# A change to a kernel

A Trainium2 kernel in raw Bass for eight cores. Each change is traced through the code before it is run; then its result is given, and at the end why.

## The inputs

From the reference program:

~~~python
kernel_name = 'mk_prb_d1_jaxref_2048_74f4a0'
def setup_inputs(seed: int = 0):
    np.random.seed(seed)
    _w = jnp.asarray
    def _L0_attn_setup():
        import jax, jax.numpy as jnp
        import numpy as np
        EPS = 1.1920929e-07
        def _rms(x):
            return x * jax.lax.rsqrt(jnp.mean(x * x, axis=-1, keepdims=True) + EPS)
        key = jax.random.key(seed)
        k0, k1, k2, k3 = jax.random.split(key, 4)
        B, S, D, DFF = (4, 2048, 2048, 8192)
        x = jax.random.normal(k0, (B, S, D), dtype=jnp.float32)
        w_qkv = jax.random.normal(k1, (3 * D, D), dtype=jnp.float32) * 0.02
        w_swiglu = jax.random.normal(k2, (2 * DFF, D), dtype=jnp.float32) * 0.02
        w_out = jax.random.normal(k3, (D, DFF), dtype=jnp.float32) * 0.02
        return {'x': x, 'w_qkv': w_qkv, 'w_swiglu': w_swiglu, 'w_out': w_out}
    _L0_attn_in = _L0_attn_setup()
    def _L0_ffn_setup():
        import jax, jax.numpy as jnp
        import numpy as np
        HIDDEN = 2048
        INTER = 8192
        SCALE = 64.0
        def fwht(x):
            orig_shape = x.shape
            n = orig_shape[-1]
            x = x.reshape(-1, n)
            h = 1
            while h < n:
                x = x.reshape(-1, n // (2 * h), 2, h)
                a, b = (x[:, :, 0, :], x[:, :, 1, :])
                x = jnp.stack([a + b, a - b], axis=2).reshape(-1, n)
                h *= 2
            return (x / jnp.sqrt(jnp.asarray(n, x.dtype))).reshape(orig_shape)
        key = jax.random.key(seed)
        ks = jax.random.split(key, 8)
        inp = jax.random.normal(ks[0], (4, 2048, HIDDEN), dtype=jnp.float32)
        SU_ug = jnp.where(jax.random.bernoulli(ks[1], 0.5, (HIDDEN,)), 1.0, -1.0).astype(jnp.float32)
        SU_dp = jnp.where(jax.random.bernoulli(ks[2], 0.5, (INTER,)), 1.0, -1.0).astype(jnp.float32)
        Wscale_ug = jax.random.uniform(ks[3], (2 * INTER,), jnp.float32, 0.5, 1.5)
        Wscale_dp = jax.random.uniform(ks[4], (HIDDEN,), jnp.float32, 0.5, 1.5)
        W_up = jax.random.normal(ks[5], (INTER, HIDDEN), dtype=jnp.float32) * 0.02
        W_gate = jax.random.normal(ks[6], (INTER, HIDDEN), dtype=jnp.float32) * 0.02
        W_down = jax.random.normal(ks[7], (HIDDEN, INTER), dtype=jnp.float32) * 0.02
        return {'input': inp, 'SU_ug': SU_ug, 'SU_dp': SU_dp, 'Wscale_ug': Wscale_ug, 'Wscale_dp': Wscale_dp, 'W_up': W_up, 'W_gate': W_gate, 'W_down': W_down}
    _L0_ffn_in = _L0_ffn_setup()
    _d = {
        "L0_attn_x": _L0_attn_in["x"],
        "L0_attn_w_qkv": _L0_attn_in["w_qkv"],
        "L0_attn_w_swiglu": _L0_attn_in["w_swiglu"],
        "L0_attn_w_out": _L0_attn_in["w_out"],
        "L0_ffn_SU_ug": _L0_ffn_in["SU_ug"],
        "L0_ffn_SU_dp": _L0_ffn_in["SU_dp"],
        "L0_ffn_Wscale_ug": _L0_ffn_in["Wscale_ug"],
        "L0_ffn_Wscale_dp": _L0_ffn_in["Wscale_dp"],
        "L0_ffn_W_up": _L0_ffn_in["W_up"],
        "L0_ffn_W_gate": _L0_ffn_in["W_gate"],
        "L0_ffn_W_down": _L0_ffn_in["W_down"],
    }
    _x0 = _d["L0_attn_x"]
    _d["L0_attn_x"] = jax.random.normal(jax.random.fold_in(jax.random.key(seed), 1), (2, 8192, 2048), dtype=_x0.dtype)
    del _x0
    return _d
~~~

## The kernel

This version passes the check below. Parts that the changes do not touch are left out, as marked.

~~~python
import numpy as np
import ml_dtypes
import concourse.bass as bass
import concourse.mybir as mybir
from contextlib import ExitStack
from concourse.bass_utils import run_bass_kernel_spmd
F32 = mybir.dt.float32
BF16 = mybir.dt.bfloat16
AF = mybir.ActivationFunctionType
ALU = mybir.AluOpType
D = 2048
T = 2048
NT = 4
TTK = 512
KCH = 16
NB = 48
NO = 16
# ... lines 18 to 27 left out
class Prog:
    def __init__(self, nc, es):
# ... lines 30 to 42 left out
        self.wdT = ap("wdT", [128, 128, 1024], F32, kind=inp)
# ... lines 44 to 52 left out
        self.xq_sp = ap("xq_sp", [NT, 128, KCH, TTK], BF16, kind=mid)
# ... lines 54 to 56 left out
        self.res_sp = ap("res_sp", [16, 128, T], F32, kind=mid)
        self.proj_sp = ap("proj_sp", [16, 128, T], F32, kind=mid)
        self.wdm_sp = ap("wdm_sp", [16, 128, 64 * 128], F32, kind=mid)
# ... lines 60 to 64 left out
        self.cmsk = sb("cmsk", [128, 4], F32)
# ... lines 66 to 73 left out
        self.bank = [es.enter_context(nc.psum_tensor(f"bank{i}", [128, TTK], F32)) for i in range(8)]
    def place(self, name, off, shape, dt):
        return self.nc.alloc_sbuf_tensor_at(name, shape, dt, offset=self.base + int(off))
    def at(self, name, kb, shape, dt):
        return self.place(name, (128 + kb) * KB, shape, dt)
    def sem(self, name):
        return self.es.enter_context(self.nc.semaphore(name))
    def sems(self, name, n):
        return [self.sem(f"{name}{i}") for i in range(n)]
    def w0(self, kc, c0, n):
        a = c0 // 512 * 8192 + kc * 512 + c0 % 512
        return self.big[:, a:a + n]
# ... lines 86 to 91 stand in the diff
        s = g.sem
        self.c_in = g.sems("f_c_in", 8)
        self.on_dv = s("f_on_dv")
        self.c_dv = s("f_c_dv")
        self.w_in = g.sems("f_w_in", 8)
        self.fm_in, self.tm_in = g.sems("f_fm_in", 5), g.sems("f_tm_in", 2)
# ... lines 98 to 103 stand in the diff
        self.os_dv, self.os_ac, self.ov_dv = s("o_os_dv"), s("o_os_ac"), s("o_ov_dv")
        self.odg_dv, self.ob_pe, self.ob_ac, self.os_st = s("o_dg_dv"), s("o_b_pe"), s("o_b_ac"), s("o_s_st")
        self.oxq_dv, self.oxq_st = s("o_xq_dv"), s("o_xq_st")
        self.rx_in, self.rx_dv, self.rx_st = g.sems("o_rx_in", 2), s("o_rx_dv"), g.sems("o_rx_st", 2)
        at = g.at
        self.xt = [at(f"f_xt{i}", 4 * i, [128, D], BF16) for i in range(2)]
        self.bco = at("f_bco", 8, [128, 512], F32)
        self.ot = [at(f"f_ot{i}", 10 + 2 * i, [128, TTK], F32) for i in range(2)]
        self.odg = at("f_odg", 10, [128, 640], F32)
        self.eye = at("f_eye", 14, [128, 128], F32)
        self.dg = at("f_dg", 14.5, [128, 128], F32)
        self.ones = at("f_ones", 15, [128, 128], F32)
# ... lines 116 to 118 left out
        self.xc = [at(f"f_xc{i}", 32 + 4 * i, [128, D], BF16) for i in range(5)]
        self.w = [at(f"f_w{i}", 52 + 4 * i, [128, D], BF16) for i in range(3)]
        self.wv = [at(f"f_wv{i}", 64 + 2 * i, [128, TTK], F32) for i in range(2)]
        self.rx = [at(f"f_rx{i}", 68 + 2 * i, [128, TTK], F32) for i in range(2)]
        self.junk = at("f_junk", 72, [128, TTK], BF16)
        self.smt = at("f_smt", 73, [128, 64], F32)
        self.bn = at("f_bn", 73.25, [128, 48], F32)
        self.os = at("f_os", 73.5, [128, 16], F32)
        self.xo = at("f_xo", 74, [128, D], BF16)
        self.tu = at("f_tu", 74, [128, 64], F32)
        self.tg = at("f_tg", 74.25, [128, 64], F32)
        self.td = at("f_td", 74.5, [128, 16], F32)
# ... lines 131 to 152 stand in the diff
                q.wait_ge(self.st_dv, 4 * (b - 1))
            q.dma_start(out=self.xt[b % 2][:, :], in_=g.xf_tm[b]).then_inc(self.tm_in[b % 2], 16)
        def weight(i):
            half, c = divmod(i, 4)
            q.dma_start(out=g.big[:, 8192 * i:8192 * i + 8192], in_=g.wqkvT[1 + half, c]
                        ).then_inc(self.w_in[i], 16)
        tm(0)
        fm(0)
# ... lines 161 to 185 stand in the diff
    def sync(self, s):
        g = self.g
        def rx_load(o, i):
            n = 4 * o + i
            if n >= 2:
                s.wait_ge(self.rx_st[n % 2], 16 * (n // 2))
            s.dma_start(out=self.rx[n % 2][:, :], in_=g.xo_fm[o][:, 512 * i:512 * i + 512]
                        ).then_inc(self.rx_in[n % 2], 16)
        s.dma_start(out=self.eye[:, :], in_=g.eye[:, :]).then_inc(self.c_in[7], 16)
        s.dma_start(out=g.h128sb[:, :], in_=g.h128in[:, :]).then_inc(self.c_in[0], 16)
        s.dma_start(out=g.cmsk[:, :], in_=g.cmask[:, :]).then_inc(self.c_in[1], 16)
        s.dma_start(out=self.sudp[:, :], in_=g.su_dp2[:, :]).then_inc(self.c_in[2], 16)
        s.dma_start(out=g.suug[:, :], in_=g.su_ug2[:, :]).then_inc(self.c_in[3], 16)
# ... lines 199 to 275 stand in the diff
            s.wait_ge(self.st_dv, 4 * b + 3)
            s.activation(self.sm(b, 4), self.sm(b, 2), AF.Ln).then_inc(self.sm_ac, 1)
            s.wait_ge(self.sm_ac, 2 * b + 1)
            s.activation(self.sm(b, 5), self.sm(b, 4), AF.Exp, scale=-0.5).then_inc(self.sm_ac, 1)
        def own_scale(o):
            a = 5 * o
            s.wait_ge(self.os_dv, 4 * (o + 1))
            s.activation(self.os[:, 4:5], self.os[:, 2:3], AF.Ln).then_inc(self.os_ac, 1)
            s.activation(self.os[:, 5:6], self.os[:, 3:4], AF.Ln).then_inc(self.os_ac, 1)
            s.wait_ge(self.os_ac, a + 2)
# ... lines 286 to 310 stand in the diff
            s.activation(self.sm(b, 11), self.sm(b, 10), AF.Ln, scale=1.0 / D,
                         bias=self.sm(b, 3)).then_inc(self.sg_ac, 1)
# ... lines 313 to 327 stand in the diff
                    s.wait_ge(self.rx_dv, 8 * o)
                s.copy(self.bco[:, :], self.ps_b[:, :]).then_inc(self.ob_ac, 1)
# ... lines 330 to 332 left out
                s.copy(self.s0[:, :], self.ps_b[:, 0:128]).then_inc(self.ob_ac, 1)
    def vector(self, v):
        g = self.g
        def stats(b):
            v.wait_ge(self.tm_in[b % 2], 16 * (b // 2 + 1))
            for c in range(4):
                m = v.bn_stats(self.bn[:, 6 * c:6 * c + 6], self.xt[b % 2][:, 512 * c:512 * c + 512])
            m.then_inc(self.st_dv, 1)
            v.wait_ge(self.st_dv, 4 * b + 1)
            v.bn_aggr(self.sm(b, 0, 2), self.bn[:, 0:24]).then_inc(self.st_dv, 1)
            v.wait_ge(self.st_dv, 4 * b + 2)
            v.tensor_scalar(self.sm(b, 2), self.sm(b, 1), 1.0 + EPS_RMS, EPS_RMS * EPS_LN,
                            ALU.mult, ALU.add).then_inc(self.st_dv, 1)
            v.wait_ge(self.st_dv, 4 * b + 3)
            v.tensor_single_scalar(self.sm(b, 3), self.sm(b, 2), EPS_RMS, ALU.mult
                                   ).then_inc(self.st_dv, 1)
            if b >= 1:
                v.wait_ge(self.mb_pe, b)
            v.tensor_scalar_mul(self.dg[:, :], self.eye[:, :], self.sm(b, 0)).then_inc(self.dg_dv, 1)
        def centre(b):
# ... lines 353 to 359 stand in the diff
            for c in range(4):
                m = v.bn_stats(self.bn[:, 24 + 6 * c:30 + 6 * c], self.xo[:, 512 * c:512 * c + 512])
            m.then_inc(self.os_dv, 1)
            v.wait_ge(self.os_dv, 4 * o + 1)
            v.bn_aggr(self.os[:, 0:2], self.bn[:, 24:48]).then_inc(self.os_dv, 1)
            v.wait_ge(self.os_dv, 4 * o + 2)
            v.tensor_scalar(self.os[:, 2:3], self.os[:, 1:2], 1.0 + EPS_RMS, EPS_RMS * EPS_LN,
                            ALU.mult, ALU.add).then_inc(self.os_dv, 1)
            v.tensor_single_scalar(self.os[:, 3:4], self.os[:, 1:2], EPS_LN, ALU.add
                                   ).then_inc(self.os_dv, 1)
        def own_rows(o):
            v.wait_ge(self.os_ac, 5 * (o + 1))
            v.tensor_mul(self.os[:, 7:8], self.os[:, 0:1], self.os[:, 6:7]).then_inc(self.ov_dv, 1)
            v.tensor_single_scalar(self.os[:, 8:9], self.os[:, 11:12], 1.0, ALU.add
                                   ).then_inc(self.ov_dv, 1)
            v.tensor_mul(self.os[:, 9:10], self.os[:, 0:1], self.os[:, 11:12]).then_inc(self.ov_dv, 1)
# ... lines 376 to 378 left out
            for r in range(5):
                v.tensor_scalar_mul(self.odg[:, 128 * r:128 * r + 128], self.eye[:, :],
                                    self.os[:, 6 + r:7 + r]).then_inc(self.odg_dv, 1)
        def bcast(r):
            return self.bco[:, 128 * r:128 * r + 128].unsqueeze(1).to_broadcast([128, 4, 128])
        def own_xq(o):
            v.wait_ge(self.ofm_in, 16 * (o + 1))
            v.wait_ge(self.ob_ac, 2 * (o + 1))
            for i in range(4):
# ... lines 388 to 390 left out
                v.tensor_mul(t, x, bcast(0)).then_inc(self.oxq_dv, 1)
                v.wait_ge(self.oxq_dv, 2 * n + 1)
                v.tensor_sub(x, t, bcast(1)).then_inc(self.oxq_dv, 1)
        def own_res(o, i):
            n = 4 * o + i
            v.wait_ge(self.rx_in[n % 2], 16 * (n // 2 + 1))
            x = self.rx[n % 2][:, :].rearrange("p (k t) -> p k t", k=4)
            v.tensor_mul(x, x, bcast(2)).then_inc(self.rx_dv, 1)
            v.wait_ge(self.rx_dv, 2 * n + 1)
            v.tensor_sub(x, x, bcast(3)).then_inc(self.rx_dv, 1)
        def consts():
            v.memset(g.onesm[:, :], 1.0)
            v.memset(g.onesf[:, :], 1.0)
            v.memset(g.eps[:, 0:1], EPS_RMS)
            v.memset(g.eps[:, 1:2], 1e-6)
            v.wait_ge(self.c_in[4], 16)
            v.tensor_single_scalar(g.combu[:, :], self.tu[:, :], 64.0, ALU.mult).then_inc(self.c_dv, 1)
            v.wait_ge(self.c_in[2], 16)
            v.wait_ge(self.c_dv, 1)
            v.tensor_mul(g.combu[:, :], g.combu[:, :], self.sudp[:, :]).then_inc(self.c_dv, 1)
            v.wait_ge(self.c_in[5], 16)
            v.tensor_single_scalar(g.combg[:, :], self.tg[:, :], 64.0, ALU.mult).then_inc(self.c_dv, 1)
            v.wait_ge(self.c_in[6], 16)
# ... lines 414 to 423 stand in the diff
                                   ).then_inc(self.v_dv, 1)
            v.wait_ge(self.v_dv, n + 1)
            acc = self.acc_kv[:, 512 * c:512 * c + 512]
            if b == 0:
                v.tensor_copy(acc, self.wv[n % 2][:, :]).then_inc(self.a_dv, 1)
            else:
                v.tensor_add(acc, acc, self.wv[n % 2][:, :]).then_inc(self.a_dv, 1)
        def weights(b):
            if b == 0:
                v.tensor_copy(self.acc_w[:, :], self.w[0][:, :]).then_inc(self.aw_dv, 1)
            else:
                v.tensor_add(self.acc_w[:, :], self.acc_w[:, :], self.w[b % 3][:, :]
                             ).then_inc(self.aw_dv, 1)
        v.memset(self.ones[:, :], 1.0).then_inc(self.on_dv, 1)
        v.wait_ge(self.c_in[7], 16)
# ... lines 439 to 448 stand in the diff
                centre(b + 1)
            if first is not None:
# ... lines 451 to 465 stand in the diff
    return 32 * t + 16 + j
def gq(t, j):
# ... lines 468 to 470 left out
class Own:
    def __init__(self, g, f):
        self.g, self.f = g, f
        s = g.sem
        self.xq_in = g.sems("w_xq_in", 4)
        self.wq_in = g.sems("w_wq_in", 4)
        self.c_pe, self.cp_ac, self.sq_ac = s("w_c_pe"), s("w_cp_ac"), s("w_sq_ac")
# ... lines 478 to 481 left out
        self.r_st, self.r_in = g.sems("w_r_st", 2), s("w_r_in")
        self.z_dv, self.z_ac, self.y_dv, self.y_st = s("w_z_dv"), s("w_z_ac"), s("w_y_dv"), g.sems("w_y_st", 2)
        at = g.at
        self.slot = [at(f"w_slot{i}", 16 * i, [128, KCH * TTK], BF16) for i in range(2)]
        self.kb = at("w_kb", 32, [128, KCH * TTK], BF16)
# ... lines 487 to 498 left out
        self.ps_v = [g.bank[4], g.bank[5], g.bank[2]]
# ... lines 500 to 514 left out
    def sync(self, s):
        g, f = self.g, self.f
        def tile(t, dst, sem):
            s.dma_start(out=dst[:, :], in_=g.xq_sp[t].rearrange("p k t -> p (k t)")).then_inc(sem, 16)
# ... lines 519 to 522 left out
        s.wait_ge(f.oxq_st, 16 * NO)
        s.wait_ge(f.rx_st[0], 16 * 2 * NO)
        s.wait_ge(f.rx_st[1], 16 * 2 * NO)
        s.wait_ge(f.st_dv, 4 * NB)
        s.wait_ge(f.cen_dv, NB)
# ... lines 528 to 558 left out
    def tensor(self, pe):
        g, f = self.g, self.f
        def sums(n):
            j = n % KCH
            pe.wait_ge(self.sq_ac, n + 1)
# ... lines 564 to 567 left out
        def carries():
            pe.wait_ge(f.aw_dv, NB)
            pe.wait_ge(f.a_dv, 4 * NB)
# ... lines 571 to 574 left out
        def normed(n, w, x, bank):
            if n >= 3:
                pe.wait_ge(self.cp_ac, n - 2)
                pe.wait_ge(self.sq_ac, n - 2)
# ... lines 579 to 624 left out
    def sigma(self, s, i):
# ... lines 626 to 628 left out
        s.activation(self.sig[:, :], self.ps_s[:, :], AF.Ln, scale=1.0 / D,
                     bias=self.g.eps[:, 0:1]).then_inc(self.sg_ac, 1)
# ... lines 631 to 635 left out
    def scalar(self, s):
# ... lines 637 to 643 left out
        def ratio(t, j):
# ... lines 645 to 649 left out
            s.activation(self.wc[n % 2][:, :], self.wc[n % 2][:, :], AF.Ln,
                         bias=self.g.eps[:, 1:2]).then_inc(self.rc_ac, 1)
# ... lines 652 to 654 left out
        def weight(t, j):
            n = 16 * t + j
            s.wait_ge(self.ks_dv, n + 1)
            s.activation(self.sl(self.kb, j), self.tmp[n % 2][:, :], AF.Exp).then_inc(self.x_ac, 1)
        for t in range(NT):
            for j in range(KCH):
# ... lines 661 to 663 left out
                else:
                    s.wait_ge(f.v_pe, 4 * NB)
# ... lines 666 to 714 left out
    def vector(self, v):
        g = self.g
        def scaled(t, j):
# ... lines 718 to 723 left out
            v.tensor_mul(self.tmp[n % 2][:, :], self.sl(self.kb, j), self.sig[:, :]).then_inc(self.ks_dv, 1)
        def value(t, j):
            n = 16 * t + j
            v.wait_ge(self.x_ac, n + 1)
            v.wait_ge(self.c_pe, gv(t, j) + 1)
            if n >= 8:
                v.wait_ge(self.sc_dv, 2 * (n - 7))
            v.tensor_mul(self.sl(self.wvr, n % 8), self.ps_v[n % 3][:, :], self.sl(self.kb, j)
                         ).then_inc(self.wv_dv, 1)
# ... lines 733 to 768 left out
        for t in range(1, NT):
            for j in range(8):
                self.query(v, t - 1, 2 * j)
                self.query(v, t - 1, 2 * j + 1)
                self.result(v, t - 1, 2 * j)
# ... lines 774 to 780 stand in the diff
def unit_done(n):
    m = n - WO
    if not 0 <= m < 3 * NPIECE or m % 3 == 0:
        return None
    return 2 * (m // 3) + m % 3 - 1
def xh_at(n, late):
    m = n - XO - late
    return m // 3 if m % 3 == 0 and 0 <= m < 3 * NXH else None
def slot_of(n):
    r, m = divmod(n, 192)
# ... lines 791 to 793 left out
class Ffn:
    def __init__(self, g, own):
# ... lines 796 to 798 left out
        self.w_in = g.sems("ff_w_in", RING)
        self.f_pe = s("ff_f_pe")
        self.sg_ac, self.mid_dv = s("ff_sg_ac"), s("ff_mid_dv")
# ... lines 802 to 815 stand in the diff
        self.ps_o = [g.bank[0], g.bank[1]]
        self.ps_h = [g.bank[3], g.bank[6]]
    def mid(self, k, t):
        return self.g.big[:, k * 1024 + t * TTK:k * 1024 + (t + 1) * TTK]
    def actt(self, k, t):
        return self.own.slot[1 - t][:, k * TTK:(k + 1) * TTK]
    @staticmethod
    def nmid(st, p, t):
        return 128 * (st // 2) + 2 * p + t
    @staticmethod
    def nout(st, oc, t):
        return 32 * (st // 2) + 2 * oc + t
    def gpsimd(self, q):
        g, own = self.g, self.own
        q.wait_ge(own.r_dv, 64)
        for n in range(NSLOT):
            st, h, i = slot_of(n)
            if n >= RING:
                q.wait_ge(self.f_pe, 2 * (n - RING + 1))
            if st in (0, 2):
                src = g.wswT[i]
            elif st in (4, 6):
                src = g.wugT[i]
            elif st in (1, 3):
# ... lines 840 to 846 stand in the diff
        g, own = self.g, self.own
        def act_load(src, h):
            for t in range(2):
                s.dma_start(out=own.slot[1 - t][:, :], in_=src[2 * h + t]).then_inc(self.act_in, 16)
        def base_load(m):
# ... lines 852 to 855 left out
            src = g.res_sp if st < 4 else g.proj_sp
            s.dma_start(out=self.ob[t][:, :], in_=src[oc][:, tt * TTK:(tt + 1) * TTK]).then_inc(self.b_in[t], 16)
        def store(m):
            st, oc, t = 2 * (m // 32) + 1, (m % 32) // 2, m % 2
            tt = 2 * (m // 32 % 2) + t
            s.wait_ge(self.ob_dv, m + 1)
# ... lines 862 to 871 stand in the diff
                s.wait_ge(self.xh_pe, 2 * x)
            s.dma_start(out=self.wb[0][:, :].rearrange("p (k t) -> p k t", k=KCH),
                        in_=g.xq_sp[tt][:, :, 64 * pc:64 * pc + 64]).then_inc(self.xh_in, 16)
            if x >= 2:
                s.wait_ge(self.xh_dv, 11 * (x - 2) + 3)
# ... lines 877 to 879 left out
        for n in range(NSLOT):
# ... lines 881 to 888 left out
            if x is not None and x + 1 < NXH:
                xh_load(x + 1)
            x = xh_at(n, 3)
            if x is not None:
                s.wait_ge(self.xh_dv, 11 * (x + 1))
# ... lines 894 to 902 stand in the diff
                    if st == 1:
                        act_load(g.y_sp, 1)
                    else:
                        s.wait_ge(self.xh_st, 16 * NXH)
# ... lines 907 to 909 left out
            if st % 2 == 1 and i % 4 == 3:
                oc = i // 4
                for t in range(2):
                    store(self.nout(st, oc, t))
# ... lines 914 to 938 stand in the diff
        g, own = self.g, self.own
        for n in range(NSLOT):
            st, h, i = slot_of(n)
            w = self.ring[n % RING]
            if i == 0 and st % 2 == 0 and st > 0:
                pe.wait_ge(self.act_in, 32 * (st // 2))
            pe.wait_ge(self.w_in[n % RING], 16 * (n // RING + 1))
            wk = lambda kc: w[:, kc * 128:(kc + 1) * 128]
# ... lines 947 to 973 left out
            if x is not None:
                pe.wait_ge(self.xh_dv, 11 * x + 1)
                if x == 0:
                    pe.wait_ge(own.sg_ac, 16)
                for c in range(2):
                    pe.matmul(self.ps_h[c][:, :], g.h128sb[:, :], self.wb[0][:, c * TTK:(c + 1) * TTK],
                              start=True, stop=True).then_inc(self.xh_pe, 1)
            u = unit_done(n - 1) if n >= 1 else None
            if u is not None and u >= NPIECE:
                k = u - NPIECE
                pe.wait_ge(self.wd_dv, 6 * (u + 1))
                if k >= 1:
                    pe.wait_ge(self.wd_ac, 2 * k)
                for c in range(2):
                    pe.matmul(self.ps_h[c][:, :], g.h128sb[:, :], self.wb[k % 2][:, c * TTK:(c + 1) * TTK],
# ... lines 989 to 994 stand in the diff
                own.sigma(s, 7)
            if st % 2 == 0 and i % 2 == 1:
                p = i // 2
                for t in range(2):
# ... lines 999 to 1004 left out
                    else:
                        s.activation(self.sg[t][:, :], self.ps_g[t][:, :], AF.Silu,
                                     scale=g.combg[:, p:p + 1]).then_inc(self.sg_ac, 1)
            if 1 <= n < 17:
                own.act_sigmoid(s, 48 + n - 1)
# ... lines 1010 to 1021 stand in the diff
            u, r = divmod(o, 6)
            s, d = divmod(r, 2)
            first = self.wx[2 * (u % 2)]
            other = self.wx[2 * (u % 2) + 1] if u < NPIECE else self.wx[1]
            src = other if s == 1 else first
            dst = first if s == 1 else other
            if s == 2 and u >= NPIECE:
                dst = self.wb[u % 2]
                if u < NPIECE + 2:
                    v.wait_ge(self.wm_st[1], 16 * 64)
                else:
                    v.wait_ge(self.wd_pe, 2 * (u - NPIECE - 1))
            if r == 0 and 2 <= u <= NPIECE + 1:
                v.wait_ge(self.wm_st[u % 2 if u < NPIECE else 0], 16 * (min(u, NPIECE) // 2))
            width = 128 * 2 ** s
            i3 = src[:, :].rearrange("p (b two w) -> p b two w", two=2, w=width)
            o3 = dst[:, :].rearrange("p (b two w) -> p b two w", two=2, w=width)
            if o == 0:
                v.wait_ge(self.xh_dv, 11 * NXH)
            if r == 0:
                v.wait_ge(self.wd_in[u % 2], 16 * (u // 2 + 1))
            if o >= 1:
                v.wait_ge(self.wd_dv, o - d)
            if d == 0:
                v.tensor_add(o3[:, :, 0, :], i3[:, :, 0, :], i3[:, :, 1, :]).then_inc(self.wd_dv, 1)
            else:
                v.tensor_sub(o3[:, :, 1, :], i3[:, :, 0, :], i3[:, :, 1, :]).then_inc(self.wd_dv, 1)
        def xh_scale(x):
            v.wait_ge(self.xh_in, 32 * (x + 1))
            w = self.wb[0][:, :].rearrange("p (k t) -> p k t", k=KCH)
            v.tensor_mul(w, w, g.suug[:, :].unsqueeze(2).to_broadcast([128, KCH, 64])
                         ).then_inc(self.xh_dv, 1)
        def xh_leave(x, c):
            v.wait_ge(self.xh_pe, 2 * x + c + 1)
            s0 = self.s0[:, 64 * (x % 2):64 * (x % 2) + 64].unsqueeze(1).to_broadcast([128, 8, 64])
            v.tensor_mul(self.wx[0][:, c * TTK:(c + 1) * TTK].rearrange("p (k t) -> p k t", k=8),
                         self.ps_h[c][:, :].rearrange("p (k t) -> p k t", k=8), s0
                         ).then_inc(self.xh_dv, 1)
        def xh_stage(x, r):
            src = self.wx[r % 2]
            dst = self.wb[1] if r == 3 else self.wx[1 - r % 2]
            if r == 3 and x >= 1:
                v.wait_ge(self.xh_st, 16 * x)
            i3 = src[:, :].rearrange("p (b two w) -> p b two w", two=2, w=64 * 2 ** r)
            o3 = dst[:, :].rearrange("p (b two w) -> p b two w", two=2, w=64 * 2 ** r)
            v.wait_ge(self.xh_dv, 11 * x + 3 + 2 * r)
            v.tensor_add(o3[:, :, 0, :], i3[:, :, 0, :], i3[:, :, 1, :]).then_inc(self.xh_dv, 1)
            v.tensor_sub(o3[:, :, 1, :], i3[:, :, 0, :], i3[:, :, 1, :]).then_inc(self.xh_dv, 1)
# ... lines 1070 to 1153 left out
def _tile_w(wT):
    K, O = wT.shape
    kc, oc = K // 128, O // 128
    t = wT.reshape(kc, 128, oc, 128).transpose(2, 1, 0, 3)
    return np.ascontiguousarray(t)
def _prep_inputs(L0_attn_x, L0_attn_w_qkv, L0_attn_w_swiglu, L0_attn_w_out,
# ... lines 1160 to 1177 left out
    wdT = f(np.asarray(L0_ffn_W_down, np.float32).reshape(16, 128, 8, 8, 128)
# ... lines 1179 to 1197 left out
        m.update(xf_fm=xf_fm, xf_tm=xf_tm, xo_fm=f(xfm[b, NO * l:NO * l + NO]),
                 xo_tm=f(xtm[b, NO * l:NO * l + NO]), cmask=cm)
# ... lines 1200 to 1210 left out
~~~

## The check

Each version is built for the chip and then run in the instruction-level simulator with its race detector on. The run must end, and the outputs must be finite and agree with the reference within bounds. A version can fail by a data race, a semaphore race, a deadlock, NaN or inf, wrong values, a read of memory that it has not written, or a refusal by the build. The simulator fills memory that was never written with NaN and refuses most reads of bytes that still belong to an earlier tile.

## Change 1, to the kernel above

~~~diff
--- before.py
+++ after.py
@@ -86,6 +86,7 @@
     def w1(self, kc, c0, n):
         a = 32768 + c0 // 512 * 8192 + kc * 512 + c0 % 512
         return self.big[:, a:a + n]
+LEAD = 3
 class Foreign:
     def __init__(self, g):
         self.g = g
@@ -98,6 +99,7 @@
         self.st_dv, self.sm_ac = s("f_st_dv"), s("f_sm_ac")
         self.dg_dv, self.mb_pe = s("f_dg_dv"), s("f_mb_pe")
         self.cen_dv = s("f_cen_dv")
+        self.kr_ac = s("f_kr_ac")
         self.k_pe, self.sq_ac, self.sg_ac, self.e_ac = s("f_k_pe"), s("f_sq_ac"), s("f_sg_ac"), s("f_e_ac")
         self.v_pe, self.v_dv, self.a_dv, self.aw_dv = s("f_v_pe"), s("f_v_dv"), s("f_a_dv"), s("f_aw_dv")
         self.otm_in, self.ofm_in = s("o_tm_in"), s("o_fm_in")
@@ -131,22 +133,20 @@
         self.sudp = at("f_sudp", 74.75, [128, 64], F32)
         self.ps_k = g.bank[0:4]
         self.ps_v = g.bank[4:6]
-        self.ps_m = g.bank[6][:, 0:128]
-        self.ps_b = g.bank[7]
+        self.ps_m = [g.bank[6 + i][:, 0:128] for i in range(2)]
+        self.ps_b = g.bank[6]
     def sm(self, b, k, n=1):
         c = 16 * (b % 4) + k
         return self.smt[:, c:c + n]
     @staticmethod
-    def own_first(b):
-        return (b - 3) // 2 if b >= 3 and b % 2 == 1 and (b - 3) // 2 < NO else None
-    @staticmethod
-    def own_second(b):
-        return (b - 4) // 2 if b >= 4 and b % 2 == 0 and (b - 4) // 2 < NO else None
+    def own_at(b, step):
+        o, r = divmod(b - 5 - step, 2)
+        return o if r == 0 and 0 <= o < NO else None
     def gpsimd(self, q):
         g = self.g
         def fm(b):
             if b >= 5:
-                q.wait_ge(self.v_pe, 4 * (b - 4))
+                q.wait_ge(self.v_pe, 4 * max(b - 4, LEAD))
             q.dma_start(out=self.xc[b % 5][:, :], in_=g.xf_fm[b]).then_inc(self.fm_in[b % 5], 16)
         def tm(b):
             if b >= 2:
@@ -161,25 +161,34 @@
         weight(0)
         tm(1)
         fm(1)
-        for i in range(1, 4):
-            weight(i)
-        for i in range(4, 8):
-            weight(i)
-            if i == 4:
-                fm(2)
-                tm(2)
-        for b in range(NB):
+        tm(2)
+        fm(2)
+        weight(1)
+        weight(2)
+        weight(3)
+        tm(3)
+        fm(3)
+        weight(4)
+        weight(5)
+        tm(4)
+        fm(4)
+        weight(6)
+        weight(7)
+        for b in range(5, 7):
+            tm(b)
+            fm(b)
+        for b in range(LEAD + 1, NB):
             if b + 3 < NB:
                 fm(b + 3)
                 tm(b + 3)
-            o = self.own_first(b + 1)
+            o = self.own_at(b + 1, 0)
             if o is not None:
                 if o == 0:
                     q.wait_ge(self.c_dv, 4)
                 else:
                     q.wait_ge(self.oxq_st, 16 * o)
                 q.dma_start(out=self.xo[:, :], in_=g.xo_tm[o]).then_inc(self.otm_in, 16)
-            o = self.own_first(b)
+            o = self.own_at(b, 0)
             if o is not None:
                 q.wait_ge(self.os_dv, 4 * o + 1)
                 q.dma_start(out=self.xo[:, :], in_=g.xo_fm[o]).then_inc(self.ofm_in, 16)
@@ -199,77 +208,105 @@
         s.dma_start(out=self.tu[:, :], in_=g.wscu2[:, :]).then_inc(self.c_in[4], 16)
         s.dma_start(out=self.tg[:, :], in_=g.wscg2[:, :]).then_inc(self.c_in[5], 16)
         s.dma_start(out=self.td[:, :], in_=g.wscdp2[:, :]).then_inc(self.c_in[6], 16)
-        for b in range(NB):
-            o = self.own_first(b)
+        def rx_store(o, i):
+            n = 4 * o + i
+            s.wait_ge(self.rx_dv, 2 * (n + 1))
+            s.dma_start(out=g.res_sp[4 * i:4 * i + 4, :, 128 * o:128 * o + 128].rearrange(
+                "c p t -> p c t"),
+                in_=self.rx[n % 2][:, :].rearrange("p (c t) -> p c t", c=4)
+                ).then_inc(self.rx_st[n % 2], 16)
+        rx_load(0, 0)
+        rx_load(0, 1)
+        for b in range(LEAD + 1, NB):
+            o, x, r = (self.own_at(b, i) for i in range(3))
+            if x is not None:
+                s.wait_ge(self.oxq_dv, 8 * (x + 1))
+                s.dma_start(out=g.xq_sp[x // 4][:, :, 128 * (x % 4):128 * (x % 4) + 128],
+                            in_=self.xo[:, :].rearrange("p (k t) -> p k t", k=KCH)
+                            ).then_inc(self.oxq_st, 16)
+                for i in range(2):
+                    rx_store(x, i)
+                    rx_load(x, i + 2)
+            if r is not None:
+                for i in range(2, 4):
+                    rx_store(r, i)
+                    if r + 1 < NO:
+                        rx_load(r + 1, i - 2)
             if o is not None:
-                rx_load(o, 0)
-                rx_load(o, 1)
                 s.wait_ge(self.ob_ac, 2 * (o + 1))
                 s.dma_start(out=g.s0_sp[o], in_=self.s0[:, :]).then_inc(self.os_st, 16)
-            o = self.own_second(b)
-            if o is not None:
-                s.wait_ge(self.oxq_dv, 8 * (o + 1))
-                s.dma_start(out=g.xq_sp[o // 4][:, :, 128 * (o % 4):128 * (o % 4) + 128],
-                            in_=self.xo[:, :].rearrange("p (k t) -> p k t", k=KCH)
-                            ).then_inc(self.oxq_st, 16)
-                for i in range(4):
-                    n = 4 * o + i
-                    s.wait_ge(self.rx_dv, 2 * (n + 1))
-                    s.dma_start(out=g.res_sp[4 * i:4 * i + 4, :, 128 * o:128 * o + 128].rearrange(
-                        "c p t -> p c t"),
-                        in_=self.rx[n % 2][:, :].rearrange("p (c t) -> p c t", c=4)
-                        ).then_inc(self.rx_st[n % 2], 16)
-                    if i < 2:
-                        rx_load(o, i + 2)
     def tensor(self, pe):
         g = self.g
-        def keys(b):
-            pe.wait_ge(self.cen_dv, b + 1)
-            for c in range(4):
-                if b == 0:
-                    pe.wait_ge(self.w_in[c], 16)
-                else:
-                    pe.wait_ge(self.e_ac, 4 * (b - 1) + c + 1)
-                for kc in range(KCH):
-                    m = pe.matmul(self.ps_k[c][:, :], self.xc[b % 5][:, 128 * kc:128 * kc + 128],
-                                  g.w0(kc, 512 * c, 512), start=(kc == 0), stop=(kc == KCH - 1))
-                m.then_inc(self.k_pe, 1)
+        def keys(b, c, bank):
+            for kc in range(KCH):
+                m = pe.matmul(bank[:, :], self.xc[b % 5][:, 128 * kc:128 * kc + 128],
+                              g.w0(kc, 512 * c, 512), start=(kc == 0), stop=(kc == KCH - 1))
+            m.then_inc(self.k_pe, 1)
+        def values(b, c, n):
+            if n >= 2:
+                pe.wait_ge(self.v_dv, n - 1)
+            for kc in range(KCH):
+                m = pe.matmul(self.ps_v[n % 2][:, :], self.xc[b % 5][:, 128 * kc:128 * kc + 128],
+                              g.w1(kc, 512 * c, 512), start=(kc == 0), stop=(kc == KCH - 1))
+            m.then_inc(self.v_pe, 1)
         def spread(b):
             pe.wait_ge(self.dg_dv, b + 1)
-            if b >= 1:
-                pe.wait_ge(self.cen_dv, b)
-            pe.matmul(self.ps_m, self.ones[:, :], self.dg[:, :], start=True, stop=True
+            if b >= 2:
+                pe.wait_ge(self.cen_dv, b - 1)
+            o = self.own_at(b - 3, 0)
+            if o is not None:
+                pe.wait_ge(self.ob_ac, 2 * (o + 1))
+            pe.matmul(self.ps_m[b % 2], self.ones[:, :], self.dg[:, :], start=True, stop=True
                       ).then_inc(self.mb_pe, 1)
         def own_spread(o, i):
             pe.wait_ge(self.odg_dv, 5 * (o + 1))
+            pe.wait_ge(self.cen_dv, 2 * o + 7)
             if o or i:
                 pe.wait_ge(self.ob_ac, 2 * o + i)
             w = 128 if i else 512
             pe.matmul(self.ps_b[:, 0:w], self.ones[:, :], self.odg[:, 512 * i:512 * i + w],
                       start=True, stop=True).then_inc(self.ob_pe, 1)
-        def values(b, o):
-            for c in range(4):
-                n = 4 * b + c
-                if o is not None and c >= 2:
-                    own_spread(o, c - 2)
-                if b == 0:
-                    pe.wait_ge(self.w_in[4 + c], 16)
-                if n >= 2:
-                    pe.wait_ge(self.v_dv, n - 1)
-                for kc in range(KCH):
-                    m = pe.matmul(self.ps_v[n % 2][:, :], self.xc[b % 5][:, 128 * kc:128 * kc + 128],
-                                  g.w1(kc, 512 * c, 512), start=(kc == 0), stop=(kc == KCH - 1))
-                m.then_inc(self.v_pe, 1)
         pe.wait_ge(self.on_dv, 1)
         spread(0)
         spread(1)
-        for b in range(NB):
-            keys(b)
-            if b + 2 < NB:
-                spread(b + 2)
-            if b >= 1:
-                values(b - 1, self.own_first(b))
-        values(NB - 1, None)
+        for c in range(4):
+            pe.wait_ge(self.w_in[c], 16)
+            for b in range(LEAD):
+                n = LEAD * c + b
+                if c == 0:
+                    pe.wait_ge(self.cen_dv, b + 1)
+                if n >= 4:
+                    pe.wait_ge(self.kr_ac, n - 3)
+                keys(b, c, self.ps_k[n % 4])
+                if c == 0 and b == 0:
+                    spread(2)
+            if c == 2:
+                spread(3)
+        pe.wait_ge(self.cen_dv, LEAD + 1)
+        for c in range(4):
+            pe.wait_ge(self.w_in[4 + c], 16)
+            for b in range(LEAD):
+                values(b, c, LEAD * c + b)
+            if c == 0:
+                pe.wait_ge(self.kr_ac, 4 * LEAD)
+            keys(LEAD, c, self.ps_k[c])
+            if c == 2:
+                spread(4)
+        for b in range(LEAD + 1, NB + 1):
+            if b < NB:
+                pe.wait_ge(self.cen_dv, b + 1)
+                for c in range(4):
+                    pe.wait_ge(self.e_ac, 4 * (b - 1) + c + 1)
+                    keys(b, c, self.ps_k[c])
+                if b == LEAD + 1:
+                    spread(5)
+                if b + 2 < NB:
+                    spread(b + 2)
+            o = self.own_at(b, 0)
+            for c in range(4):
+                if o is not None and c >= 2:
+                    own_spread(o, c - 2)
+                values(b - 1, c, 4 * (b - 1) + c)
     def scalar(self, s):
         g = self.g
         def scale(b):
@@ -286,25 +323,13 @@
             s.activation(self.os[:, 6:7], self.os[:, 4:5], AF.Exp, scale=-0.5).then_inc(self.os_ac, 1)
             s.activation(self.os[:, 11:12], self.os[:, 5:6], AF.Exp, scale=-0.5).then_inc(self.os_ac, 1)
             s.activation(self.os[:, 12:13], self.os[:, 4:5], AF.Exp, scale=0.5).then_inc(self.os_ac, 1)
-        def square(b, c):
-            s.wait_ge(self.k_pe, 4 * b + c + 1)
-            if b or c:
-                s.wait_ge(self.sq_ac, 4 * b + c)
-            s.activation(self.junk[:, :], self.ps_k[c][:, :], AF.Square,
+        def square(b, c, n, bank):
+            s.wait_ge(self.k_pe, n + 1)
+            if n:
+                s.wait_ge(self.sq_ac, n)
+            s.activation(self.junk[:, :], bank[:, :], AF.Square,
                          accum_out=self.sm(b, 6 + c)).then_inc(self.sq_ac, 1)
-        scale(0)
-        scale(1)
-        for b in range(NB):
-            square(b, 0)
-            square(b, 1)
-            if b + 2 < NB:
-                scale(b + 2)
-            square(b, 2)
-            o = self.own_first(b)
-            if o is not None:
-                own_scale(o)
-            square(b, 3)
-            s.wait_ge(self.sq_ac, 4 * (b + 1))
+        def factor(b):
             s.activation(self.junk[:, 0:4], self.sm(b, 6, 4), AF.Copy,
                          accum_out=self.sm(b, 10)).then_inc(self.sg_ac, 1)
             s.wait_ge(self.sg_ac, 3 * b + 1)
@@ -313,15 +338,44 @@
             s.wait_ge(self.sg_ac, 3 * b + 2)
             s.activation(self.sm(b, 12), self.sm(b, 11), AF.Exp, scale=-0.5).then_inc(self.sg_ac, 1)
             s.wait_ge(self.sg_ac, 3 * b + 3)
-            if b == 0:
-                s.wait_ge(self.c_in[1], 16)
-            if b >= 3:
-                s.wait_ge(self.v_dv, 4 * (b - 2))
-                s.wait_ge(self.aw_dv, b - 2)
+        def weight(b, c, src):
+            s.activation(self.w[b % 3][:, 512 * c:512 * c + 512], src, AF.Exp,
+                         scale=self.sm(b, 12), bias=g.cmsk[:, b // 16:b // 16 + 1]).then_inc(self.e_ac, 1)
+        for b in range(LEAD):
+            scale(b)
+        for c in range(4):
+            for b in range(LEAD):
+                n = LEAD * c + b
+                square(b, c, n, self.ps_k[n % 4])
+                s.copy(self.w[b][:, 512 * c:512 * c + 512], self.ps_k[n % 4][:, :]).then_inc(self.kr_ac, 1)
+        s.wait_ge(self.c_in[1], 16)
+        s.wait_ge(self.sq_ac, 4 * LEAD)
+        s.wait_ge(self.kr_ac, 4 * LEAD)
+        for b in range(LEAD):
+            factor(b)
             for c in range(4):
-                s.activation(self.w[b % 3][:, 512 * c:512 * c + 512], self.ps_k[c][:, :], AF.Exp,
-                             scale=self.sm(b, 12), bias=g.cmsk[:, b // 16:b // 16 + 1]
-                             ).then_inc(self.e_ac, 1)
+                weight(b, c, self.w[b][:, 512 * c:512 * c + 512])
+        scale(LEAD)
+        for b in range(LEAD, NB):
+            square(b, 0, 4 * b, self.ps_k[0])
+            square(b, 1, 4 * b + 1, self.ps_k[1])
+            if b == LEAD:
+                scale(4)
+            elif b == LEAD + 1:
+                scale(5)
+            if b > LEAD and b + 2 < NB:
+                scale(b + 2)
+            square(b, 2, 4 * b + 2, self.ps_k[2])
+            o = self.own_at(b, 0)
+            if o is not None:
+                own_scale(o)
+            square(b, 3, 4 * b + 3, self.ps_k[3])
+            s.wait_ge(self.sq_ac, 4 * (b + 1))
+            factor(b)
+            s.wait_ge(self.v_dv, 4 * max(b - 2, LEAD))
+            s.wait_ge(self.aw_dv, b - 2)
+            for c in range(4):
+                weight(b, c, self.ps_k[c][:, :])
             if o is not None:
                 s.wait_ge(self.ob_pe, 2 * o + 1)
                 if o >= 1:
@@ -353,7 +407,7 @@
             v.wait_ge(self.mb_pe, b + 1)
             v.wait_ge(self.fm_in[b % 5], 16 * (b // 5 + 1))
             x = self.xc[b % 5][:, :].rearrange("p (k t) -> p k t", k=KCH)
-            v.tensor_sub(x, x, self.ps_m.unsqueeze(1).to_broadcast([128, KCH, 128])
+            v.tensor_sub(x, x, self.ps_m[b % 2].unsqueeze(1).to_broadcast([128, KCH, 128])
                          ).then_inc(self.cen_dv, 1)
         def own_stats(o):
             v.wait_ge(self.otm_in, 16 * (o + 1))
@@ -414,10 +468,8 @@
             v.tensor_single_scalar(g.combdp[:, :], self.td[:, :], 64.0, ALU.mult).then_inc(self.c_dv, 1)
             v.wait_ge(self.c_in[0], 16)
             v.wait_ge(self.c_in[3], 16)
-        def value(b, c):
-            n = 4 * b + c
+        def value(b, c, n):
             v.wait_ge(self.v_pe, n + 1)
-            v.wait_ge(self.e_ac, n + 1)
             v.wait_ge(self.sm_ac, 2 * (b + 1))
             v.scalar_tensor_tensor(self.wv[n % 2][:, :], self.ps_v[n % 2][:, :], self.sm(b, 5),
                                    self.w[b % 3][:, 512 * c:512 * c + 512], ALU.mult, ALU.mult
@@ -439,10 +491,28 @@
         stats(0)
         stats(1)
         centre(0)
-        for b in range(NB + 1):
+        stats(2)
+        centre(1)
+        centre(2)
+        consts()
+        stats(3)
+        centre(3)
+        v.wait_ge(self.e_ac, 4 * LEAD)
+        for b in range(LEAD):
+            weights(b)
+        for c in range(4):
+            for b in range(LEAD):
+                value(b, c, LEAD * c + b)
+            if c == 1:
+                stats(4)
+            if c == 2:
+                centre(4)
+        for b in range(LEAD + 1, NB + 1):
+            if b == LEAD + 1:
+                stats(5)
             if b + 2 < NB:
                 stats(b + 2)
-            first, second = self.own_first(b), self.own_second(b)
+            first, second, third = (self.own_at(b, i) for i in range(3))
             if first is not None:
                 own_stats(first)
             if b + 1 < NB:
@@ -451,15 +521,14 @@
                 own_rows(first)
             if second is not None:
                 own_xq(second)
-            if b == 0:
-                consts()
-            if b >= 1:
-                v.wait_ge(self.e_ac, 4 * b)
-                weights(b - 1)
-                for c in range(4):
-                    value(b - 1, c)
-                    if second is not None:
-                        own_res(second, c)
+            v.wait_ge(self.e_ac, 4 * b)
+            weights(b - 1)
+            for c in range(4):
+                value(b - 1, c, 4 * (b - 1) + c)
+                if second is not None and c % 2 == 1:
+                    own_res(second, c // 2)
+                if third is not None and c % 2 == 0:
+                    own_res(third, 2 + c // 2)
 def gk(t, j):
     return 32 * t + j
 def gv(t, j):
@@ -774,7 +843,7 @@
                 self.result(v, t - 1, 2 * j + 1)
 NSLOT = 768
 NPIECE = 128
-RING = 5
+RING = 4
 NXH = 32
 XO = 18
 WO = XO + 3 * NXH + 3
@@ -802,14 +871,14 @@
         self.b_in, self.ob_dv, self.ob_st = g.sems("ff_b_in", 2), s("ff_ob_dv"), g.sems("ff_ob_st", 2)
         self.xh_in, self.xh_dv, self.xh_pe, self.xh_st = s("xh_in"), s("xh_dv"), s("xh_pe"), s("xh_st")
         self.wm_st, self.wd_in, self.wd_dv = g.sems("ff_wm_st", 2), g.sems("ff_wd_in", 2), s("ff_wd_dv")
-        self.wd_pe, self.wd_ac, self.wd_st = s("ff_wd_pe"), s("ff_wd_ac"), s("ff_wd_st")
+        self.wd_pe, self.wd_ac, self.wd_st = s("ff_wd_pe"), s("ff_wd_ac"), g.sems("ff_wd_st", 2)
         at = g.at
-        self.ring = [at(f"ff_ring{i}", kb, [128, 2048], BF16) for i, kb in enumerate((52, 56, 60, 64, 48))]
+        self.ring = [at(f"ff_ring{i}", kb, [128, 2048], BF16) for i, kb in enumerate((52, 56, 60, 64))]
         self.sg = [at(f"ff_sg{i}", 32 + 2 * i, [128, TTK], F32) for i in range(2)]
         self.ob = [at(f"ff_ob{i}", 36 + 2 * i, [128, TTK], F32) for i in range(2)]
         self.wx = [at(f"ff_wx{i}", kb, [128, 1024], F32) for i, kb in enumerate((40, 44, 68, 72))]
         self.wb = [at(f"ff_wb{i}", 72 + 2 * i, [128, 1024], BF16) for i in range(2)]
-        self.we = at("ff_we", 76, [128, 1024], BF16)
+        self.we = [at(f"ff_we{i}", kb, [128, 1024], BF16) for i, kb in enumerate((76, 48))]
         self.s0 = at("ff_s0", 76, [128, 128], F32)
         self.ps_u = [g.bank[4], g.bank[5]]
         self.ps_g = [g.bank[2], g.bank[7]]
@@ -840,7 +909,8 @@
                 src = g.woutT[i // 4][:, 16 * (i % 4):16 * (i % 4) + 16, :]
             else:
                 if st == 5 and i % 4 == 0:
-                    q.wait_ge(self.wd_st, 16 * 8 * (i // 4 + 1))
+                    for k in range(2):
+                        q.wait_ge(self.wd_st[k], 16 * 4 * (i // 4 + 1))
                 src = g.wdh_sp[i // 4][:, 2048 * (i % 4):2048 * (i % 4) + 2048]
             q.dma_start(out=self.ring[n % RING][:, :], in_=src).then_inc(self.w_in[n % RING], 16)
     def sync(self, s):
@@ -862,10 +932,6 @@
             dst = g.proj_sp[oc][:, tt * TTK:(tt + 1) * TTK] if st < 4 else g.out_fm[oc * 128:(oc + 1) * 128,
                                                            tt * TTK:(tt + 1) * TTK]
             s.dma_start(out=dst, in_=self.ob[t][:, :]).then_inc(self.ob_st[t], 16)
-        def unit_load(u):
-            src = g.wdT[u] if u < NPIECE else g.wdm_sp[(u - NPIECE) // 8][
-                :, 1024 * (u % 8):1024 * (u % 8) + 1024]
-            s.dma_start(out=self.wx[2 * (u % 2)][:, :], in_=src).then_inc(self.wd_in[u % 2], 16)
         def xh_load(x):
             tt, pc = divmod(x, 8)
             if x >= 1:
@@ -894,9 +960,6 @@
                 s.dma_start(out=g.xh_sp[x // 8][:, :, 64 * (x % 8):64 * (x % 8) + 64],
                             in_=self.wb[1][:, :].rearrange("p (k t) -> p k t", k=KCH)
                             ).then_inc(self.xh_st, 16)
-                if x == NXH - 1:
-                    unit_load(0)
-                    unit_load(1)
             if st % 2 == 1 and i == 0:
                 if st < 7:
                     s.wait_ge(self.f_pe, 2 * n)
@@ -914,25 +977,12 @@
                 if oc < 15:
                     for t in range(2):
                         base_load(self.nout(st, oc + 1, t))
-            u = unit_done(n)
-            if u is not None:
-                s.wait_ge(self.wd_dv, 6 * (u + 1))
-                if u >= NPIECE - 2 and u <= NPIECE:
-                    for i in range(2):
-                        s.wait_ge(self.wm_st[i], 16 * (63 if u < NPIECE else 64))
-                if u + 2 < 2 * NPIECE:
-                    unit_load(u + 2)
-                if u < NPIECE:
-                    s.dma_start(out=g.wdm_sp[u // 8].rearrange("p (a k o) -> p a k o", a=8, k=8)[
-                        :, :, u % 8, :],
-                        in_=self.wx[2 * (u % 2) + 1][:, :].rearrange("p (a o) -> p a o", a=8)
-                        ).then_inc(self.wm_st[u % 2], 16)
             u = unit_done(n - 2) if n >= 2 else None
             if u is not None and u >= NPIECE:
                 k = u - NPIECE
                 s.wait_ge(self.wd_ac, 2 * (k + 1))
                 s.dma_start(out=g.wdh_sp[k // 8][:, 1024 * (k % 8):1024 * (k % 8) + 1024],
-                            in_=self.we[:, :]).then_inc(self.wd_st, 16)
+                            in_=self.we[k % 2][:, :]).then_inc(self.wd_st[k % 2], 16)
         s.wait_ge(self.ob_st[0], 16 * 64)
         s.wait_ge(self.ob_st[1], 16 * 64)
     def tensor(self, pe):
@@ -989,6 +1039,10 @@
                               start=True, stop=True).then_inc(self.wd_pe, 1)
     def scalar(self, s):
         g, own = self.g, self.own
+        def unit_load(u):
+            src = g.wdT[u] if u < NPIECE else g.wdm_sp[(u - NPIECE) // 8][
+                :, 1024 * (u % 8):1024 * (u % 8) + 1024]
+            s.dma_start(out=self.wx[2 * (u % 2)][:, :], in_=src).then_inc(self.wd_in[u % 2], 16)
         for n in range(NSLOT):
             st, h, i = slot_of(n)
             if n == 0:
@@ -1010,12 +1064,29 @@
             u = unit_done(n - 1) if n >= 1 else None
             if u is not None and u >= NPIECE:
                 k = u - NPIECE
-                if k >= 1:
-                    s.wait_ge(self.wd_st, 16 * k)
+                if k >= 2:
+                    s.wait_ge(self.wd_st[k % 2], 16 * (k // 2))
                 for c in range(2):
                     s.wait_ge(self.wd_pe, 2 * k + c + 1)
-                    s.activation(self.we[:, c * TTK:(c + 1) * TTK], self.ps_h[c][:, :], AF.Copy,
+                    s.activation(self.we[k % 2][:, c * TTK:(c + 1) * TTK], self.ps_h[c][:, :], AF.Copy,
                                  scale=C2).then_inc(self.wd_ac, 1)
+            if n == WO - 2:
+                s.wait_ge(self.xh_dv, 11 * NXH)
+                unit_load(0)
+                unit_load(1)
+            u = unit_done(n)
+            if u is not None:
+                s.wait_ge(self.wd_dv, 6 * (u + 1))
+                if u >= NPIECE - 2 and u <= NPIECE:
+                    for i in range(2):
+                        s.wait_ge(self.wm_st[i], 16 * (63 if u < NPIECE else 64))
+                if u + 2 < 2 * NPIECE:
+                    unit_load(u + 2)
+                if u < NPIECE:
+                    s.dma_start(out=g.wdm_sp[u // 8].rearrange("p (a k o) -> p a k o", a=8, k=8)[
+                        :, :, u % 8, :],
+                        in_=self.wx[2 * (u % 2) + 1][:, :].rearrange("p (a o) -> p a o", a=8)
+                        ).then_inc(self.wm_st[u % 2], 16)
     def vector(self, v):
         g, own = self.g, self.own
         def transform(o):
~~~

### Trace

1. The hunks in order.
 - `LEAD = 3` and semaphore `kr_ac` are new.
 - `ps_m` becomes halves of banks 6 and 7; `ps_b` moves to bank 6. `own_at(b, step)` replaces `own_first` and `own_second`.
 - gpsimd: loads are reordered, and `fm` waits `v_pe >= 4*max(b-4, 3)`.
 - sync: `rx` loads and stores are split over two block steps.
 - tensor: blocks 0 to 2 run column-major, then block 3, then a steady loop from 4.
 - scalar: `kr_ac` copies raw keys to `w`; `factor` and `weight` follow; `scale` moves.
 - vector: `value` loses its `e_ac` wait; prologue stats and centres are reordered; `own_res` is split.
 - Ffn: `RING` goes 5 to 4, `we` becomes two buffers (76 and 48), `wd_st` two semaphores, and the unit loads and the `wdm_sp` stores move from sync to scalar.

2. Bank 6 sharing. Does `own_spread` overwrite a mean that is still needed? For o=0 it runs at b=5 and waits `cen_dv >= 7`, so `centre(6)`, the reader of `spread(6)` in bank 6, is done. The next even spread is 8: `own_at(5, 0)` gives 0, so it waits `ob_ac >= 2`, after both copies out of `ps_b`. For o=15, at b=35, the wait is `cen_dv >= 37`, and `spread(38)` waits `ob_ac >= 32`. Those two waits keep the uses of bank 6 apart.

3. Mean chain at the start. `spread(2)` follows `keys(0, 0)` and needs `dg_dv >= 3`; `stats(2)` needs `mb_pe >= 2`, already reached. `spread(3)` follows c=2 and `stats(3)` needs `mb_pe >= 3`. `stats(4)` needs `mb_pe >= 4`, and `spread(4)` comes after `keys(3, 2)`, which vector's `centre(4)` awaits after c=2. No cycle appears: the values of c=2 need `w_in[6]` and `v_dv` up to n-1.

4. gpsimd waits. `tm(4)` waits `st_dv >= 12` (`stats(2)`), reached before any late weight is needed. Weights 4 to 7 are all issued before `tm(5)` (`st_dv >= 16`) and `fm(5)` (`v_pe >= 12`). `fm(7)` reuses slot 2, whose last value is n = 3*3+2 = 11, so `v_pe >= 12` covers it. `fm(8)` waits 16, block 3 complete. The loads follow their readers.

5. Key banks in the prologue. Piece n uses `ps_k[n % 4]` and waits `kr_ac >= n-3`, the copy of piece n-4. The copy stands after the square on ScalarE, a strict FIFO queue in the Trainium skill's PSUM page. Block 3 waits `kr_ac >= 12` before bank 0 is reused. The in-place exponent waits `kr_ac >= 12` and `sq_ac >= 12`; `factor` orders its `junk` writes through `sg_ac`.

6. `w` and `wv`. Vector waits `e_ac >= 12` before the prologue weights and values, so the wait removed from `value` is replaced; the steady loop has `v.wait_ge(self.e_ac, 4 * b)`. `weight(3, ...)` overwrites `w[0]` after `v_dv >= 12` and `aw_dv >= 1`. `weight(4, ...)` waits 12 and 2. These cover all readers.

7. The statistics table. `sm(b, k)` is column `16 * (b % 4) + k`, so block 4 shares block 0's sixteen columns. Who still reads block 0 when block 4 writes? Vector's order in the prologue is: values of c=0, values of c=1, `stats(4)`, values of c=2, `centre(4)`, values of c=3. `stats(4)` writes columns 0 to 3. The reads of columns 3 and 6 to 12 for block 0 are in `factor(0)` and `weight(0, ...)`, finished by `e_ac >= 12`, so that half is safe.

8. Columns 4 and 5 are ScalarE's. `scale(4)` writes `self.sm(b, 4)` and `self.sm(b, 5)`, columns 4 and 5. `value(0, 2, 6)` and `value(0, 3, 9)` read `self.sm(b, 5)`, column 5, as their pointer scalar, and both stand after `stats(4)` on vector. What holds `scale(4)` back? Its body waits `st_dv >= 19`, the third increment of `stats(4)`, then for its Exp `sm_ac >= 9`. Before it on the queue come `scale(3)`, `square(3, 0)` (`k_pe >= 13`) and `square(3, 1)` (`k_pe >= 14`).

9. Could one of these imply the late values? `k_pe` 14 comes from `keys(3, 1)`, which follows the matmuls of values c=1 and precedes those of c=2. `st_dv` 19 comes before value n=6 on vector. Neither covers n=6 or n=9. In the other direction, `value(0, ...)` waits only `sm_ac >= 2`, already met, and the highest such wait in the prologue is 6 for block 2, while `scale(4)` brings `sm_ac` to 10. `centre(4)` waits `mb_pe` and `fm_in`; `spread(4)` waits `dg_dv` and `cen_dv`. No path orders `scale(4)`'s Exp against `value(0, 3, 9)`.

10. Timing of that pair. After `keys(3, 1)` the tensor queue still has three 16-matmul value groups of c=2, sixteen matmuls of `keys(3, 2)`, `spread(4)` and then the first c=3 group before n=9 is ready. `scale(4)` needs two small activations after its waits, so its write probably lands first and n=9 is scaled with block 4's factor. That would also disturb the numbers, but the missing order exists on every schedule.

11. Does the steady loop share this? `stats(b+2)` there stands after `values(b-2)`, run in the preceding vector iteration, so `st_dv` carries the order to `scale(b+2)`. `stats(5)` likewise follows all of `value(1, ...)`. Only block 4 is exposed, and `value(0, ...)` is the victim.

12. Own tiles. `bco` for o is written after `rx_dv >= 8*o`; at b=7, o=1, that needs `own_res(0, 3)` after value c=2, while `own_spread(1, 1)` stands before c=3. The order closes without a cycle. `rx_load(0, 2)` and its partner wait on the store just issued.

13. Ffn. `we[1]` at 48 takes the removed fifth ring slot, and each `wd_st` reaches 64 per eight units, as `16 * 4` asks. The unit DMAs on scalar issue from an allowed queue. Vector's per-slot order is left out, so a stall through `wd_dv` cannot be judged from what is printed.

14. Forecast. The unordered access to column 5 of the statistics table, ScalarE's `scale(4)` against vector's `value(0, 2, 6)` and `value(0, 3, 9)`, lies early in the run and on every schedule. Wrong values would come only at the end, behind the race. A data race is expected first.

Verdict before the run: it fails with a data race (chance of passing: 4 in 100).

### Result

The version failed with a data race.

~~~text
RaceCondition: Single-core race (core 0)
READ(f_acc_w_54) without proper synchronization with prior op WRITE(f_acc_w_54) which is DVE instruction #46, but this READ is only synchronized with DVE instructions through #44.
Prior Instruction I-39409 : DVE TensorCopy out=[dt.float32@f_acc_w_54_set:[[2048, 128], [1, 2048]]] in=[dt.bfloat16@f_w0_61_set:[[2048, 128], [1, 2048]]]  update:S[f_aw_dv]++1
Current Instruction I-39410 : DVE TensorTensor out=[dt.float32@f_acc_w_54_set:[[2048, 128], [1, 2048]]] in=[dt.float32@f_acc_w_54_set:[[2048, 128], [1, 2048]], dt.bfloat16@f_w1_62_set:[[2048, 128], [1, 2048]]] op=AluOpType.add  update:S[f_aw_dv]++1
~~~

## Trying a fix

The message names two VectorE instructions on `f_acc_w_54`: I-39409, the copy of `w[0]` into `acc_w`, is DVE #46, and I-39410, the add of `w[1]`, reads it while ordered only through #44. They are `weights(0)` and `weights(1)`. Change 1's loop `for b in range(LEAD): weights(b)` runs them back to back; before, the `v_dv` waits inside `value` stood between two calls. The add inside `weights(2)` has the same gap. A repair is to wait for the previous `aw_dv` increment; inside `weights` it serves every call. The trace missed this and predicted another fault, steps 7 to 10, which the stop leaves untested: `scale(4)` rewrites column 5 while `value(0, 2, 6)` and `value(0, 3, 9)` may still read it. The last read is n=9, so `scale(4)` must wait for `v_dv` 10.

~~~diff
--- before.py
+++ after.py
@@ -361,4 +361,5 @@
             square(b, 1, 4 * b + 1, self.ps_k[1])
             if b == LEAD:
+                s.wait_ge(self.v_dv, 3 * LEAD + 1)
                 scale(4)
             elif b == LEAD + 1:
@@ -485,4 +486,5 @@
                 v.tensor_copy(self.acc_w[:, :], self.w[0][:, :]).then_inc(self.aw_dv, 1)
             else:
+                v.wait_ge(self.aw_dv, b)
                 v.tensor_add(self.acc_w[:, :], self.acc_w[:, :], self.w[b % 3][:, :]
                              ).then_inc(self.aw_dv, 1)
~~~

`weights(b)` waits for exactly the b increments before it, so it cannot stall. The ScalarE wait for `v_dv` 10 needs `values(0, 3, 9)`, `spread(4)` and `centre(4)`; none of them waits for `scale(4)` or `square(3, 2)`, so no cycle closes. Both races should go. The remaining risk is a fault hidden behind them, chiefly in the FFN, where the unit loads moved to ScalarE and the vector order per slot is left out. Chance of passing: 80 in 100.

The patched version failed with a data race.

~~~text
RaceCondition: Single-core race (core 0)
WRITE(ff_wx3_107) without proper synchronization with prior op READ(ff_wb1_109) that updates xh_st to 512, but this WRITE only waited on xh_st >= 496. The prior op is SDMA packets on HWDGE queue of SP (qSPDynamicHW) engines 0,1,2,3,4,5,6,7,8,9,10,11,12,13,14,15 (#371 on engine 0).
Prior Instruction I-852 :  SP DMACopy out=[dt.bfloat16@xh_sp_set+3146176:[[512, 2048], [1, 1], [1, 64]]] in=[dt.bfloat16@ff_wb1_109_set:[[1024, 128], [64, 16], [1, 64]]] queue=qSPDynamicHW mode=Copy oob_is_err=True cce_op=AluOpType.bypass single_packet=False ant_dge_precooked=False  update:S[xh_st]+=16
[cut]
~~~

### A second try, on top of the first

The first fault is gone; one that it hid now shows. The cut message says that a write of `ff_wx3` waited only for `xh_st` 496, while the SP store reading `ff_wb1` brings it to 512. `wx[3]` lies at 72 to 76, `wb[1]` at 74 to 76. The count 496 is 16*31, the `xh_stage` wait of the last piece; the store after it is unwaited. The write is unit 1's first stage in the transform. Before change 1, `unit_load(1)` followed that store on SP's queue, so within a ring its packets came after the store's reads, and `wd_in` carried that order. Change 1 moved the load to ScalarE's queue. The transform must wait for `xh_st` 16*NXH itself; at `o == 0` the wait covers every later use of 74 to 76.

~~~diff
--- before.py
+++ after.py
@@ -1112,4 +1112,5 @@
             if o == 0:
                 v.wait_ge(self.xh_dv, 11 * NXH)
+                v.wait_ge(self.xh_st, 16 * NXH)
             if r == 0:
                 v.wait_ge(self.wd_in[u % 2], 16 * (u // 2 + 1))
~~~

The wait counts all 32 stores, 512, so the last read of `wb[1]` ends before `wx[3]` is written. It should not stall: SP issues that store once `xh_dv` reaches 352, which VectorE has already supplied, and before the change `unit_load(0)` came behind the same store. The unit stores keep their `wm_st` waits and the loads their `wd_dv` waits. Another order that only the shared SP queue gave, or a stall in the left-out slot order, remains possible. Chance of passing: 82 in 100.

The patched version passed the check.

The run confirms that the two adds and the `wx[3]` write are now ordered, though the patched version was not run on a chip. It does not show that the `v_dv` wait before `scale(4)` was needed: that hunk was not tested alone. "`scale(4)` must wait for `v_dv` 10" is too strong; separate columns would serve. "The transform must wait for `xh_st` 16*NXH itself" is too strong as well: ScalarE could wait for that count before `unit_load(1)`, and `wd_in` would carry the order as before. The last patch cures; the wait could stand as late as `o == 6`, where `wx[3]` is first written, since unit 0 touches only `wx[0]` and `wx[1]`.

## Why change 1 failed

The deciding rule rests on the Trainium skill's VectorE page: between a write on VectorE and its own later read of those bytes a wait or an explicit drain is needed, since the automatic DRAIN after an op is not a visibility fence. That page measured about the last 32 bf16 columns stale when a copy of a tile's tail directly followed its write. What a chip would return for the full-width fp32 add here was not tried. Before the change, each `weights(b - 1)` was followed by four `value` calls with their `v_dv` waits.

The second fault rests on another rule. Within one ring a later packet's write comes after an earlier packet's read, so the shared queue, together with VectorE's wait for the load's `wd_in`, protected the bytes of `wb[1]`. No ring orders the packets of two queues, and `xh_dv` counts VectorE's work, not the store's read. Once the loads leave the queue, a wait for the store's own semaphore at its full count gives the order back.

The trace in hindsight. The forecast of a data race held, but not through the pair it named. Step 6 passed over the fault: "Vector waits `e_ac >= 12` before the prologue weights and values" orders the `w` reads, but no step tested `acc_w` between the consecutive `weights(b)` calls. Step 14 is false in expecting the race over column 5 first; the message names `acc_w`, and nothing in the runs contradicts the missing order of step 10. Step 1 is false in calling `ps_m` halves of banks 6 and 7: `[:, 0:128]` is a quarter of a 512-column bank.

The trace's own fault, `scale(4)` against `value(0, 2, 6)` and `value(0, 3, 9)` over column 5, was never reported: the first run stopped before it could be, and the first try already carried the wait that closes it. Step 9's counts recompute: `keys(3, 1)` gives `k_pe` 14, and `sm_ac` reaches 10.

Step 13 left vector's per-slot order open; the patched version ran to its end, so no stall through `wd_dv` occurs there. The step allowed the unit DMAs on scalar because the queue is permitted, and did not ask what the old queue had ordered. The run of the first try showed that gap.

To carry over. When a change brings together two instructions of one engine of which the later reads what the earlier wrote, as this prologue does with the adds into `acc_w` on VectorE, list the waits that used to stand between them and check that the read still waits for the write. When a DMA moves to another queue, list the earlier DMAs of its old queue whose buffers it or its dependents overwrite, and check that a semaphore now carries each order.
